# A change to a kernel

A Trainium2 kernel in raw Bass. Each change is traced through the code before it is run; then its result is given, and at the end why.

## The inputs

From the reference program:

~~~python
kernel_name = 'mk_xattn_ffn_d4_seqx_r8_cc85b9'
~~~

The reference program's inputs, by name, type and shape:

~~~text
x: float32 [32, 64, 128]
ctx_1024: float32 [32, 64, 128]
mask_Bx1xSxS2_ik0: int32 [32, 1, 64, 64]
L0_ffn_w1: float32 [512, 128]
L0_ffn_conv_w: float32 [512, 1, 3]
L0_ffn_conv_b: float32 [512]
L0_ffn_w2: float32 [128, 512]
L1_xattn_Wk: float32 [128, 128]
L1_xattn_Wq: float32 [128, 128]
L1_xattn_Wv: float32 [128, 128]
L1_xattn_Wu: float32 [128, 128]
L1_xattn_bu: float32 [128]
L1_ffn_Wg: float32 [128, 8]
L1_ffn_bg: float32 [8]
L1_ffn_W1: float32 [8, 128, 512]
L1_ffn_b1: float32 [8, 512]
L1_ffn_W2: float32 [8, 512, 128]
L1_ffn_b2: float32 [8, 128]
L2_xattn_Wq: float32 [16, 128, 8]
L2_xattn_Wk: float32 [16, 128, 8]
L2_xattn_Wv: float32 [16, 128, 8]
L2_xattn_Wo: float32 [128, 128]
L2_xattn_bo: float32 [128]
L2_ffn_phi: float32 [128, 64, 32]
L2_ffn_W: float32 [64, 128, 128]
L2_ffn_b: float32 [64, 128]
L3_xattn_Wq: float32 [128, 128]
L3_xattn_bq: float32 [128]
L3_xattn_Wk: float32 [128, 128]
L3_xattn_bk: float32 [128]
L3_xattn_Wv: float32 [128, 128]
L3_xattn_bv: float32 [128]
L3_xattn_Wo: float32 [128, 128]
L3_xattn_bo: float32 [128]
L3_ffn_proj_w: float32 [6, 128]
L3_ffn_anchors: float32 [6, 6]
L3_ffn_routing_temp: float32 []
L3_ffn_w1: float32 [6, 128, 64]
L3_ffn_w2: float32 [6, 64, 128]
~~~

## The kernel

This version passes the check below. Parts that the changes do not touch are left out, as marked.

~~~python
from contextlib import ExitStack
import concourse.bass as bass
from concourse import mybir
F32 = mybir.dt.float32
BF16 = mybir.dt.bfloat16
I32 = mybir.dt.int32
ALU = mybir.AluOpType
ACT = mybir.ActivationFunctionType
AX = mybir.AxisListType
B, S, D = 32, 64, 128
N = B * S
T = N // 128
G = 4
TILES = 39
# ... lines 15 to 22 left out
        self.nc, self.name, self.ctx, self.own = nc, name, ExitStack(), []
# ... lines 24 to 38 left out
class Norm:
    def __init__(self, nc, core, st, name, banks, by_quarters=False):
        self.nc, self.core, self.banks, self.by_quarters = nc, core, banks, by_quarters
# ... lines 42 to 54 left out
    def normalise(self, dve, g):
# ... lines 56 to 61 left out
        for t in (4 * g, 4 * g + 1):
            nc.vector.tensor_scalar(xn[:, t, :], x[:, t, :], self.meanvar[:, t, 0:1], self.rstd[:, t:t + 1],
                                    ALU.subtract, ALU.mult).then_inc(self.xn_v, 1)
# ... lines 65 to 67 left out
    def take_v(self, dve, g):
        dve.wait_ge(self.turned_done, g + 1)
        out, own = self.rows(g) if self.by_quarters else (self.core.xnT[:, 512 * g:512 * g + 512], self.banks[g])
# ... lines 71 to 82 left out
    def take_a(self, act, g):
        act.wait_ge(self.turned_done, g + 1)
        out, own = self.rows(g) if self.by_quarters else (self.core.xnT[:, 512 * g:512 * g + 512], self.banks[g])
        self.nc.scalar.activation(out, own, ACT.Copy).then_inc(self.xnT_a, 1)
# ... lines 87 to 93 left out
class Queries:
    def __init__(self, nc, core, st, w, norm, banks, kT, own_values, values, ring):
        self.nc, self.core, self.w, self.norm, self.banks = nc, core, w, norm, banks
# ... lines 97 to 99 left out
    def ask(self, pe, g):
        self.norm.ready(pe, g)
        self.nc.tensor.matmul(self.banks[g], self.w["Wq"][:], self.core.xnT[:, 512 * g:512 * g + 512], start=True, stop=True).then_inc(self.q_made, 1)
# ... lines 103 to 108 left out
    def lay_apart(self, pool):
        nc, T_, DK = self.nc, T, 8
        apart = self.values.rearrange("p (t m b g d) -> p t m b g d", t=T_, m=8, b=2, g=2)
        nc.gpsimd.memset(self.values, 0.0).then_inc(self.zeroed, 1)
        pool.wait_ge(self.zeroed, 1)
        for g in range(2):
            rows = slice(64 * g, 64 * g + 64)
            own = self.own_values[rows].rearrange("p (t b m d) -> p b t m d", b=2, m=8, d=DK)
            for b in range(2):
                nc.gpsimd.tensor_copy(apart[rows, :, :, b, g, :], own[:, b]).then_inc(self.zeroed, 1)
# ... lines 119 to 121 left out
    def lay(self, g, copy):
        apart = self.values.rearrange("p (t m b g d) -> p t m b g d", t=T, m=8, b=2, g=2)
        rows = slice(64 * g, 64 * g + 64)
        own = self.own_values[rows].rearrange("p (t b m d) -> p b t m d", b=2, m=8, d=8)
        for b in range(2):
            copy(apart[rows, :, :, b, g, :], own[:, b]).then_inc(self.zeroed, 1)
    def spread(self, t):
        return spread_heads(self.nc, self.core, self.kT, self.ring[t % 4], t)
def spread_heads(nc, core, kT, out, t):
    own = kT[:, 128 * t:128 * t + 128].unsqueeze(1).broadcast_to([128, 8, 128])
# ... lines 132 to 184 left out
def warp(nc, core):
    ctxT, xnT, R = core.ctxT, core.xnT, 16
    W = S + 1
    costs_dram = nc.dram_tensor("costs", [B, S, S], F32, kind="Internal").ap()
    with Step(nc, "warp") as st:
# ... lines 190 to 225 left out
        core.bit_meanvar = core.gates[:].rearrange("p t e -> p (t e)")[:, 0:2 * T].rearrange("p (t n) -> p t n", n=2)
# ... lines 227 to 244 left out
        quarter = lambda q: slice(32 * q, 32 * q + 32)
        by_head = lambda bank: bank[:].rearrange("p b s -> p (b s)").rearrange("p (q h d) -> p h d q", q=4, h=8)
        by_row = costs_dram.rearrange("(t h) i j -> h i t j", h=2)
        @block.sync
        def _(sp):
# ... lines 250 to 252 left out
            for q in range(4):
                sp.wait_ge(cost_out[q], 32)
                sp.dma_start(mine[quarter(q)], costs_dram[:, R * q:R * q + R, :]).then_inc(cost_in[q], 16)
# ... lines 256 to 260 left out
        def _(pool):
# ... lines 262 to 269 left out
            nc.gpsimd.tensor_tensor(rest[:, 0, :], core.conv_bias[:], core.bias_parts[:], ALU.subtract).then_inc(part_step, 1)
# ... lines 271 to 273 left out
            nc.gpsimd.tensor_tensor(rest[:, 1, :], rest[:, 0, :], parts[:, 0, :], ALU.subtract).then_inc(part_step, 1)
# ... lines 275 to 281 left out
            low, mid = slice(64, 65), slice(32, 33)
# ... lines 283 to 287 left out
            nc.gpsimd.tensor_tensor(core.biases[:], core.biases[:], core.bias16[:], ALU.subtract).then_inc(split_step, 1)
            pool.wait_ge(split_step, 2)
            nc.gpsimd.tensor_copy(core.bias16[mid], core.biases[mid]).then_inc(split_step, 1)
            nc.gpsimd.tensor_copy(core.bias16[low], core.biases[low]).then_inc(split_step, 1)
            pool.wait_ge(split_step, 4)
            nc.gpsimd.tensor_tensor(core.biases[low], core.biases[low], core.bias16[low], ALU.subtract).then_inc(split_step, 1)
            pool.wait_ge(split_step, 5)
            nc.gpsimd.tensor_copy(core.bias16[low], core.biases[low])
        @block.scalar
        def _(act):
            for k in range(2):
                half = slice(1024 * k, 1024 * k + 1024)
                nc.scalar.activation(xsq[:, half], xnT[:, half], ACT.Square).then_inc(xsq_done, 1)
# ... lines 301 to 311 left out
            nc.scalar.activation(cq.rearrange("p q b k -> p b q k"), ctxT[:].rearrange("p (b q k) -> p b q k", q=4, k=16),
                                 ACT.Copy).then_inc(cq_done, 1)
            act.wait_ge(core.loaded["l1"], core.l1["loads"])
            for g in range(G):
                act.wait_ge(part_done, 2 * g + 1)
                nc.scalar.activation(core.l1_asked[:, g, :, 1], by_head(dist_ps[0]), ACT.Copy).then_inc(v_read, 1)
# ... lines 318 to 321 left out
                nc.scalar.activation(by_head_keys[:, g], by_head(dist_ps[1]), ACT.Copy).then_inc(k_read, 1)
            for g in range(G):
                act.wait_ge(keys_turned, g + 1)
                for i in range(2):
                    rows = slice(64 * i, 64 * i + 64)
                    last = nc.scalar.activation(core.l1_values[rows, 8 * g:8 * g + 8, :, i, :],
                                                moved[g % 2][rows].rearrange("p m (b k) -> p b m k", k=16), ACT.Copy)
# ... lines 329 to 338 left out
            nc.scalar.activation(core.biases[:, 2, :], last_bias, ACT.Copy).then_inc(bias_taken, 1)
        @block.tensor
        def _(pe):
            sq = xsq[:].rearrange("p (t h j) -> p t h j", h=2, j=S)
            for k in range(2):
# ... lines 344 to 346 left out
                for t in range(8 * k, 8 * k + 8):
                    for h in range(2):
# ... lines 349 to 351 left out
                        nc.tensor.matmul(o, ctxT[:, tok], xnT[:, tok], start=False, stop=False)
# ... lines 353 to 381 left out
            for n, w in enumerate((core.l3, core.l2)):
                pe.wait_ge(core.loaded[w["name"]], w["loads"])
                of_parity = w["Wv"][:].rearrange("p (m g d) -> p g m d", g=2, d=8)
                for c in range(8):
                    if n or c >= 2:
                        pe.wait_ge(early_taken, 8 * n + c - 1)
                    bank = moved[2 + c % 2][:].rearrange("p k d -> p (k d)")
                    if c < G:
                        last = nc.tensor.matmul(bank, w["Wk"][:], ctxT[:, 512 * c:512 * c + 512], start=True, stop=True)
                    else:
                        for b in range(8):
                            own = ctxT[:, 512 * (c - G) + S * b:512 * (c - G) + S * b + S]
                            for g in range(2):
                                last = nc.tensor.matmul(bank[64 * g:64 * g + 64, 64 * b:64 * b + 64], own, of_parity[:, g], start=True, stop=True)
# ... lines 396 to 421 left out
        def _(dve):
# ... lines 423 to 427 left out
            for k in range(2):
# ... lines 429 to 435 left out
                nc.vector.tensor_tensor(q, q, a, ALU.subtract).then_inc(cost_step, 1)
                dve.wait_ge(cost_step, n + 2)
                nc.vector.scalar_tensor_tensor(r, c, 2.0, r, ALU.subtract, ALU.mult).then_inc(cost_step, 1)
# ... lines 439 to 452 left out
            nc.vector.tensor_scalar(scaled, scaled, ROUND, 1.0, ALU.subtract, ALU.min).then_inc(clipped, 1)
# ... lines 454 to 466 left out
            for i in range(S):
                q, r = divmod(i, R)
                P = quarter(q)
                if r == 0:
                    if q:
                        dve.wait_ge(row_done, i)
                        nc.vector.tensor_copy(table[P, 0, :], table[quarter(q - 1), R, :]).then_inc(border_done, 1)
# ... lines 474 to 495 left out
            nc.vector.tensor_tensor(stops16[:, :, 1:S], running16[:, :, 1:S], running16[:, :, 0:S - 1], ALU.subtract).then_inc(rise_done, 1)
            dve.wait_ge(rise_done, 2)
            for k in range(S):
                q, r = divmod(S - 1 - k, R)
                P = quarter(q)
                if k:
                    dve.wait_ge(exit_done, k)
                if r == R - 1 and q < 3:
                    nc.vector.tensor_copy(entries[P, q, r:r + 1], exits[quarter(q + 1), q + 1, 0:1]).then_inc(carried, 1)
# ... lines 505 to 531 left out
def bit_ffn(nc, core):
    H, C = 512, 4
    x, xn = core.x, core.xn
    with Step(nc, "bit") as st:
# ... lines 536 to 568 left out
        norm = Norm(nc, core, st, "ln2", [bank[:] for bank in up] + [turned[:].rearrange("p b s -> p (b s)")], True)
        asked_done = st.sem("asked_done")
        by_head = lambda bank: bank.rearrange("p (q h d) -> p h d q", q=4, h=8)
# ... lines 572 to 575 left out
        def _(pool):
# ... lines 577 to 579 left out
            for t in range(4, T):
                pool.wait_ge(in_lifted, 5 * (t // 4) + t % 4 + 2)
                nc.gpsimd.tensor_scalar(xs[:, t, :], lifted[:, t, :], ROUND, in_scale[:, t:t + 1], ALU.subtract,
# ... lines 583 to 652 left out
        def _(act):
# ... lines 654 to 658 left out
            def take_in(g):
                act.wait_ge(turned_done, g + 1)
                mine = slice(8 * g, 8 * g + 8)
                nc.scalar.activation(inT[:, 1, mine, :], turned[:], ACT.Copy).then_inc(inT_done, 1)
                nc.scalar.activation(inT[:, 0, mine, 1:S], turned[:, :, 0:S - 1], ACT.Copy).then_inc(inT_done, 1)
                nc.scalar.activation(inT[:, 2, mine, 0:S - 1], turned[:, :, 1:S], ACT.Copy).then_inc(inT_done, 1)
# ... lines 665 to 669 left out
            def take_out(t):
# ... lines 671 to 673 left out
                nc.scalar.activation(wholeT[t % 2][:], wholeT_ps[t % 2][:], ACT.Copy).then_inc(wholeT_taken, 1)
# ... lines 675 to 699 left out
            for g in (0, 2):
                act.wait_ge(asked_done, g + 1)
                nc.scalar.activation(core.l1_asked[:, g, :, 0], by_head(norm.banks[g]), ACT.Copy)
        @block.vector
        def _(dve):
            def normalise(g):
                for t in (4 * g, 4 * g + 1):
                    last = nc.vector.tensor_scalar(xn[:, t, :], x[:, t, :], meanvar[:, t, 0:1], rstd[:, t:t + 1],
                                                   ALU.subtract, ALU.mult)
# ... lines 709 to 724 left out
            def settle(t):
                dve.wait_ge(in_lifted, t + 2)
                nc.vector.tensor_scalar(xs[:, t, :], lifted[:, t, :], ROUND, in_scale[:, t:t + 1], ALU.subtract, ALU.mult).then_inc(xs_done, 1)
# ... lines 728 to 793 left out
def attend(nc, core, name, score, value, output, mix_scale, spread, keys, prepared, next_norm, sets=1, loads=(), read=None,
# ... lines 795 to 798 left out
    with Step(nc, name) as st:
# ... lines 800 to 808 left out
        mix = st.ps("mix", [128, 512])
# ... lines 810 to 817 left out
        both = [bank[:].rearrange("p n s -> p (n s)") for bank in scores]
# ... lines 819 to 826 left out
        def _(pool):
            def spread_keys(t):
                if t >= 4:
                    pool.wait_ge(score_done, t - 3)
                spread(keys[t % 4], t).then_inc(keys_done, 1)
# ... lines 832 to 845 left out
        def _(pe):
# ... lines 847 to 861 left out
            def mix_tile(t):
# ... lines 863 to 866 left out
                for m in range(8):
                    j = m % 4
                    last = nc.tensor.matmul(mix[32 * j:32 * j + 32, 128 * (m // 4):128 * (m // 4) + 128], value(t, m),
                                            probT[t % 2][:, m, :], start=True, stop=True, tile_position=(0, 32 * j))
# ... lines 871 to 896 left out
            for g in range(G):
# ... lines 898 to 902 left out
                if read:
                    norm.ready(pe, g)
                    read(pe, g, mix).then_inc(read_done, 1)
        @block.scalar
        def _(act):
            def take_mix(t):
# ... lines 909 to 911 left out
                nc.scalar.activation(mixedT[t % 2][:].rearrange("p i s -> p (i s)"), mix[:, 0:256], ACT.Copy,
# ... lines 913 to 923 left out
            def take_turned(t, j, ready, done):
# ... lines 925 to 927 left out
                nc.scalar.activation(probT[t % 2][:, 4 * j:4 * j + 4, :], turned[j][:], ACT.Copy).then_inc(done, 1)
# ... lines 929 to 952 left out
            if on_act:
                act.wait_ge(read_done, G)
                on_act(act, mix)
        @block.vector
        def _(dve):
# ... lines 958 to 1017 left out
            if on_dve:
                dve.wait_ge(read_done, G)
                on_dve(dve, mix)
# ... lines 1021 to 1023 left out
def l1_attention(nc, core, loads):
    H = 8
    wu, asked, values = core.l1["Wu"], core.l1_asked, core.l1_values
    normed = (core.xn[:].rearrange("p t d -> p (t d)"), core.xnT[:])
    ring = [normed[p // 2][:, 1024 * (p % 2):1024 * (p % 2) + 1024] for p in range(4)]
    def score(out, own, t):
        own = own.rearrange("p (j h s) -> p h j s", j=2, h=H)
# ... lines 1031 to 1040 left out
    def route_group(pe, g, bank):
        if g == 0:
            pe.wait_ge(core.loaded["gate"], 32)
        for t in range(4 * g, 4 * g + 4):
            last = nc.tensor.matmul(bank[:, 8 * t:8 * t + 128], core.xnT[:, 128 * t:128 * t + 128],
                                    core.Wg[:].unsqueeze(1).broadcast_to([128, 16, 8]), start=True, stop=True)
        return last
    def take_gates(dve, bank):
        nc.vector.tensor_tensor(core.gates[:], bank[:, 0:8 * T].rearrange("p (t e) -> p t e", e=8),
# ... lines 1050 to 1059 left out
def choose_two(nc, st, dve, act_half, done, logits, first, weights, E):
# ... lines 1061 to 1086 left out
    nc.vector.tensor_tensor(share[:, 0], top[:, 0], top[:, 1], ALU.subtract).then_inc(act_half[0], 1)
# ... lines 1088 to 1101 left out
    core.moe_w1, core.moe_w2 = room("w1", [128, E, F]), room("w2", [128, E, C * D])
    core.sums = room("sums", [128, 2, 128], BF16)
    core.count, core.block_no, core.lane, core.spare_row = room("count", [128, 128]), room("block_no", [128, 2 * T]), room("lane", [128, 1]), room("spare_row", [128, TILES])
    core.moe_in = life.enter_context(nc.semaphore("moe_in"))
# ... lines 1106 to 1108 left out
def moe(nc, core):
    E, F, C, M = 8, 512, 4, 2 * T
    a, x, xn, xnT = core.a, core.x, core.xn, core.xnT
# ... lines 1112 to 1114 left out
    with Step(nc, "expert") as st:
# ... lines 1116 to 1135 left out
        given = [xnT[:, 128 * r:128 * r + 128] for r in range(RING)]
# ... lines 1137 to 1144 left out
        gap_done, exp_done, either_done, rank_done = st.sem("gap_done"), st.sem("exp_done"), st.sem("either_done"), st.sem("rank_done")
# ... lines 1146 to 1155 left out
        flat = lambda bank: bank[:].rearrange("p c s -> p (c s)")
        norm = Norm(nc, core, st, "ln4", [up[0][:], up[1][:], flat(turned[0]), flat(turned[1])])
        values, ring = core.l1_keys[:].rearrange("p g j h k q -> p (g j h k q)"), core.l1_values[:].rearrange("p b q i k -> p (b q i k)")
        core.l2_values, core.l2_ring = values, [ring[:, 1024 * n:1024 * n + 1024] for n in range(4)]
        core.l2_queries = queries = Queries(nc, core, st, core.l2, norm, [bank[:] for bank in moved + down], core.early[:, 0:N],
# ... lines 1161 to 1181 left out
        def _(pool):
# ... lines 1183 to 1198 left out
            queries.spread(0).then_inc(first_keys, 1)
# ... lines 1200 to 1297 left out
        def _(act):
            act.wait_ge(gap_done, 1)
            nc.scalar.activation(share[:, 1], share[:, 0], ACT.Exp).then_inc(exp_done, 1)
            act.wait_ge(core.moe_in, 112)
            for q in range(4):
                act.wait_ge(equal_done, q + 1)
                nc.scalar.activation(rows[:, 8 * q:8 * q + 8, 1, :], equals[:, 8 * q:8 * q + 8, :], ACT.Copy,
# ... lines 1305 to 1310 left out
            def take_hidden(i):
# ... lines 1312 to 1314 left out
                nc.scalar.activation(hiddenT[i % 2], turned[i % 2][:], ACT.Copy).then_inc(hiddenT_done, 1)
            def prepare_side(n):
# ... lines 1317 to 1319 left out
                nc.scalar.activation(side(k, t), core.ident[:], ACT.Copy, scale=share[:, 3 - k, t:t + 1]).then_inc(side_done, 1)
# ... lines 1321 to 1329 left out
            queries.lay(0, lambda out, own: nc.scalar.activation(out, own, ACT.Copy))
# ... lines 1331 to 1344 left out
        def _(dve):
# ... lines 1346 to 1365 left out
            nc.vector.tensor_tensor(share[:, 0], top[:, 1], top[:, 0], ALU.subtract).then_inc(gap_done, 1)
# ... lines 1367 to 1371 left out
            done(nc.vector.tensor_tensor(starts[:], ends[:], tiles[:], ALU.subtract))
# ... lines 1373 to 1394 left out
            high, low = row_ps[:, 0:TILES], row_ps[:, TILES:2 * TILES]
            done(nc.vector.tensor_scalar(second[:], high, 128.0, None, ALU.mult))
            done(nc.vector.tensor_tensor(held[:], second[:], low, ALU.add))
# ... lines 1398 to 1487 left out
def l3_attention(nc, core):
    E = 6
    def code_group(pe, g, bank):
        if g == 0:
            pe.wait_ge(core.loaded["code"], core.code_loads)
        for t in range(4 * g, 4 * g + 4):
            last = nc.tensor.matmul(bank[:, E * t:E * t + 20 * E], core.xnT[:, 128 * t:128 * t + 128],
                                    core.code_w[:].unsqueeze(1).broadcast_to([128, 20, E]), start=True, stop=True)
        return last
    def take_codes(act, bank):
        nc.scalar.activation(core.code[:], bank[:, 0:T * E].rearrange("p (t e) -> p t e", e=E), ACT.Tanh, scale=1.0 / 0.3)
    head_attention(nc, core, "l3", core.l3, False, core.l3_queries, "ln7", read=code_group, on_act=take_codes)
def soft_moe(nc, core):
    a = core.a
    I, SC, P4 = 8, 256, 4
    with Step(nc, "soft") as st:
# ... lines 1504 to 1506 left out
        spread = [core.l3_ring[:].rearrange("p (t s) -> p t s", t=T), st.sb("spread1", [128, T, SC])]
        comb = core.l3_values[:].rearrange("p (t s) -> p t s", t=T)
        combT = st.sb("combT", [128, 2, T, 128])
# ... lines 1510 to 1512 left out
        low = st.sb("low", [128, 2, SC])
# ... lines 1514 to 1517 left out
        outs = [st.sb(f"outs{n}", [128, 2, 2, 2, D]) for n in range(3)]
        acc = st.sb("acc", [128, T, D])
        own = st.sb("own", [128, I, T])
        neg = st.sb("neg", [128, I, T])
        gap = st.sb("gap", [128, I, T])
# ... lines 1523 to 1525 left out
        slot_ps = [st.ps(f"slot_ps{h}", [128, 2, SC]) for h in range(2)]
        turn_ps = [st.ps(f"turn_ps{n}", [128, 2, 2, 128]) for n in range(2)]
        expert_ps = [st.ps(f"expert_ps{c}", [128, 2, 2, D]) for c in range(2)]
        mix_ps = st.ps("mix_ps", [128, 4, D])
        swap_ps = st.ps("swap_ps", [128, 2, SC])
        W_in = [st.sem(f"W_in{p}") for p in range(2)]
        logit_done, logit_taken = st.sem("logit_done"), st.sem("logit_taken")
        high_step, tall_done, tall_swapped, peak_done = (st.sem("high_step"), st.sem("tall_done"), st.sem("tall_swapped"),
                                                         st.sem("peak_done"))
        own_done, neg_done, gap_done, scale_done = st.sem("own_done"), st.sem("neg_done"), st.sem("gap_done"), st.sem("scale_done")
# ... lines 1536 to 1538 left out
        turn_done, turn_taken = st.sem("turn_done"), st.sem("turn_taken")
        slot_done, slot_taken = st.sem("slot_done"), st.sem("slot_taken")
        expert_done, expert_taken = st.sem("expert_done"), st.sem("expert_taken")
        mix_done, added = st.sem("mix_done"), st.sem("added")
        token_step, put_done = st.sem("token_step"), st.sem("put_done")
        flat = lambda bank: bank[:].rearrange("p a b -> p (a b)")
        flat4 = lambda bank: bank[:].rearrange("p a b s -> p (a b s)")
        norm = Norm(nc, core, st, "ln6", [flat4(turn_ps[0]), flat4(turn_ps[1]), flat(slot_ps[0]), flat(slot_ps[1])])
        kept = core.l1_asked[:].rearrange("p g h j k q -> p (g h j k q)")
        core.l3_queries = queries = Queries(nc, core, st, core.l3, norm, [flat(swap_ps), flat4(expert_ps[0]), flat4(expert_ps[1]), flat(mix_ps)],
                                            kept[:, 0:N], kept[:, N:2 * N], core.l3_values[:], [core.l3_ring[:, 1024 * n:1024 * n + 1024] for n in range(4)])
# ... lines 1550 to 1555 stand in the diff
                if i >= 2:
                    sp.wait_ge(expert_done, 16 * (i - 1))
                    sp.wait_ge(expert_taken, 16 * (i - 1))
                for c in range(2):
                    sp.dma_start(W[i % 2][:, 4 * c:4 * c + 4, :], a["soft_W"][2 * i + c]).then_inc(W_in[i % 2], 16)
                    sp.dma_start(bias[i % 2][:, c, :], a["soft_b_rows"][2 * i + c]).then_inc(W_in[i % 2], 16)
# ... lines 1562 to 1578 stand in the diff
                pe.wait_ge(tall_done, j + 1)
                if j:
                    pe.wait_ge(peak_done, j)
                nc.tensor.matmul(swap_ps[:, 0, :], core.halves[:], tall[:], start=True, stop=True).then_inc(tall_swapped, 1)
            def swap_part(j):
                pe.wait_ge(part_done, j + 1)
                if j:
                    pe.wait_ge(total_done, j)
                nc.tensor.matmul(swap_ps[:, 1, :], core.halves[:], part[:], start=True, stop=True).then_inc(part_swapped, 1)
            def turn(i, k):
# ... lines 1589 to 1591 left out
                for c in range(2):
                    for tt in range(2):
                        last = nc.tensor.transpose(turn_ps[k % 2][:, c, tt, :], comb[:, 2 * k + tt, 128 * c:128 * c + 128],
                                                   core.ident[:])
                last.then_inc(turn_done, 1)
            def fill_slots(i, g):
                u = 8 * i + g
                pe.wait_ge(share_done, 4 * i + g // 2 + 1)
                if g:
                    pe.wait_ge(slot_taken, u)
                else:
                    pe.wait_ge(logit_taken, min(8 * i + 16, 8 * I))
                    if 1 <= i < I - 1:
                        pe.wait_ge(high_step, 7 * i + 14)
                for tt in range(2):
                    t = 2 * g + tt
                    for h in range(2):
                        rows = slice(64 * h, 64 * h + 64)
                        last = nc.tensor.matmul(slot_ps[h][:, tt, :], core.xn[rows, t, :], spread[i % 2][rows, t, :],
                                                start=True, stop=True)
                last.then_inc(slot_done, 1)
            def experts(i, g, c):
# ... lines 1614 to 1616 left out
                pe.wait_ge(slot_taken, u + 1)
                if u:
                    pe.wait_ge(expert_taken, 2 * u - 1 + c)
                for h in range(2):
                    for tt in range(2):
                        for j in range(4):
                            last = nc.tensor.matmul(expert_ps[c][32 * j:32 * j + 32, h, tt, :],
                                                    slots[u % 3][:, h, tt, 128 * c + 32 * j:128 * c + 32 * j + 32],
                                                    W[i % 2][:, 4 * c + j, :], start=True, stop=True, tile_position=(0, 32 * j))
                last.then_inc(expert_done, 1)
            def mix(i, g):
                u = 8 * i + g
                pe.wait_ge(expert_taken, 2 * u + 2)
                pe.wait_ge(turn_taken, 8 * i + g + 1)
                if u:
# ... lines 1632 to 1641 stand in the diff
            for k in range(8):
                logits(0, k)
            logits(1, 0)
            logits(1, 1)
            swap_tall(0)
            for k in range(2, 8):
                logits(1, k)
            turn(0, 0)
            turn(0, 1)
            swap_part(0)
            for k in range(2, 7):
                turn(0, k)
            for i in range(I):
                ahead = i + 1 < I
                if i:
                    experts(i - 1, 7, 0)
                    experts(i - 1, 7, 1)
                    mix(i - 1, 6)
                    swap_part(i)
                if i and ahead:
# ... lines 1662 to 1682 stand in the diff
            norm.turn(pe, 0)
            mix(I - 1, 7)
            norm.turn(pe, 1)
            queries.ask(pe, 0)
            norm.turn(pe, 2)
            pe.wait_ge(expert_taken, 16 * I)
            queries.ask(pe, 1)
            norm.turn(pe, 3)
            queries.ask(pe, 2)
            pe.wait_ge(added, 8 * I)
            queries.ask(pe, 3)
        @block.scalar
        def _(act):
            def take_logits(j, k):
# ... lines 1697 to 1703 stand in the diff
            def take_slots(i, g):
                u = 8 * i + g
                act.wait_ge(slot_done, u + 1)
                if u >= 3:
                    act.wait_ge(expert_done, 2 * u - 4)
                for h in range(2):
                    last = nc.scalar.activation(slots[u % 3][:, h], slot_ps[h][:], ACT.Copy)
                last.then_inc(slot_taken, 1)
# ... lines 1712 to 1726 stand in the diff
                nc.scalar.activation(spread[j % 2][:, quarter(k), :], spread[j % 2][:, quarter(k), :], ACT.Exp).then_inc(exp_done, 1)
            for k in range(8):
                take_logits(0, k)
            exp_comb(0, 0)
            exp_comb(0, 1)
            take_logits(1, 0)
            take_logits(1, 1)
            exp_comb(0, 2)
            exp_spread(0, 0)
            exp_comb(0, 3)
            exp_spread(0, 1)
            take_logits(1, 2)
            take_logits(1, 3)
            exp_spread(0, 2)
            exp_spread(0, 3)
            for k in range(4, 8):
                take_logits(1, k)
            for i in range(I):
                ahead = i + 1 < I
                if i and ahead:
                    take_logits(i + 1, 0)
                    take_logits(i + 1, 1)
                for k in range(7):
                    if i and ahead and k + 2 < 8:
                        take_logits(i + 1, k + 2)
                    take_turned(i, k)
                for g in range(8):
                    take_slots(i, g)
                    if g == 0:
                        take_turned(i, 7)
                    if ahead:
# ... lines 1758 to 1767 stand in the diff
                    elif g == 6:
                        norm.shift_rows(act, 0)
            norm.deviate(act, 1)
            norm.shift_rows(act, 1)
            norm.take_a(act, 0)
            norm.deviate(act, 2)
            norm.shift_rows(act, 2)
            norm.take_a(act, 1)
            norm.deviate(act, 3)
# ... lines 1777 to 1780 left out
        def _(pool):
            def lower(j, k):
                pool.wait_ge(peak_done, j + 1)
                pool.wait_ge(comb_done, 4 * j + k + 1)
                nc.gpsimd.tensor_tensor(spread[j % 2][:, quarter(k), :], spread[j % 2][:, quarter(k), :], wide(peak),
                                        ALU.subtract).then_inc(low_done, 1)
            def share(j, k):
                pool.wait_ge(inv_done, j + 1)
                nc.gpsimd.tensor_tensor(spread[j % 2][:, quarter(k), :], spread[j % 2][:, quarter(k), :], wide(inv),
# ... lines 1790 to 1804 left out
            pool.wait_ge(turn_done, 8 * I)
            queries.lay_apart(pool)
            for t in range(4):
                queries.spread(t)
        @block.vector
        def _(dve):
            def heighten(j, k, own):
                if k == 1:
                    if j:
                        dve.wait_ge(tall_done, j)
                    nc.vector.tensor_tensor(high[:], spread[j % 2][:, 0:2, :], own, ALU.max).then_inc(high_step, 1)
                elif k:
                    dve.wait_ge(high_step, 7 * j + k - 1)
                    nc.vector.tensor_tensor(high[:], high[:], own, ALU.max).then_inc(high_step, 1)
# ... lines 1819 to 1834 stand in the diff
                    dve.wait_ge(neg_done, j + 1)
                    nc.vector.tensor_tensor(gap[:, j, :], neg[:, j, :], neg[:, j - 1, :], ALU.subtract).then_inc(gap_done, 1)
                else:
                    nc.vector.tensor_copy(neg[:, 0, :], own[:, 0, :]).then_inc(neg_done, 1)
            def take_peak(j):
                dve.wait_ge(tall_swapped, j + 1)
                if j:
                    dve.wait_ge(low_done, 4 * j)
                nc.vector.tensor_tensor(peak[:], tall[:], swap_ps[:, 0, :], ALU.max).then_inc(peak_done, 1)
            def lower_first(k):
                dve.wait_ge(peak_done, 1)
                dve.wait_ge(comb_done, k + 1)
                nc.vector.tensor_tensor(spread[0][:, quarter(k), :], spread[0][:, quarter(k), :], wide(peak),
                                        ALU.subtract).then_inc(low_done, 1)
            def share_first():
                dve.wait_ge(inv_done, 1)
                nc.vector.tensor_tensor(spread[0][:, quarter(0), :], spread[0][:, quarter(0), :], wide(inv),
                                        ALU.mult).then_inc(share_done, 1)
            def add_up(j, k):
                dve.wait_ge(exp_done, 4 * j + k + 1)
                for m in range(2):
                    here = spread[j % 2][:, 4 * k + 2 * m:4 * k + 2 * m + 2, :]
# ... lines 1857 to 1860 left out
                    elif k == 0:
                        nc.vector.tensor_tensor(low[:], dve_first[-1], here, ALU.add).then_inc(sum_step, 1)
                    else:
                        dve.wait_ge(sum_step, 7 * j + 2 * k + m - 1)
                        nc.vector.tensor_tensor(low[:], low[:], here, ALU.add).then_inc(sum_step, 1)
                if k == 3:
# ... lines 1867 to 1869 left out
                    nc.vector.tensor_tensor(part[:], low[:, 0, :], low[:, 1, :], ALU.add).then_inc(part_done, 1)
# ... lines 1871 to 1877 left out
            def take_experts(i, g, c):
# ... lines 1879 to 1882 left out
                nc.vector.tensor_tensor(outs[u % 3][:, c].rearrange("p h t d -> p (h t) d"),
                                        expert_ps[c][:].rearrange("p h t d -> p (h t) d"),
                                        bias[i % 2][:, c, :].unsqueeze(1).broadcast_to([128, 4, D]),
                                        ALU.add).then_inc(expert_taken, 1)
            def add(i, g):
                u = 8 * i + g
                dve.wait_ge(mix_done, u + 1)
                if i == 0:
                    nc.vector.tensor_copy(acc[:, 2 * g:2 * g + 2, :], mix_ps[:, 0:2, :]).then_inc(added, 1)
                else:
# ... lines 1893 to 1895 left out
                    for tt in range(2):
                        t = 2 * g + tt
                        last = nc.vector.scalar_tensor_tensor(acc[:, t, :], acc[:, t, :], scale[:, i, t:t + 1],
                                                              mix_ps[:, tt, :], ALU.mult, ALU.add)
# ... lines 1900 to 1922 left out
            for k in range(8):
                survey(0, k)
            conclude(0)
            take_peak(0)
            lower_first(0)
            lower_first(1)
            survey(1, 0)
            lower_first(2)
            add_up(0, 0)
            survey(1, 1)
            lower_first(3)
            add_up(0, 1)
            survey(1, 2)
            add_up(0, 2)
            survey(1, 3)
            add_up(0, 3)
            invert(0)
            share_first()
            survey(1, 4)
            survey(1, 5)
            for i in range(I):
                ahead = i + 1 < I
                if i:
                    take_experts(i - 1, 7, 0)
                    take_experts(i - 1, 7, 1)
# ... lines 1948 to 1967 stand in the diff
                    take_experts(i, g - 1, 1)
                    if i == 0 and g == 1:
                        conclude(1)
                    if g >= 2:
                        add(i, g - 2)
                    if not ahead and g >= 3:
                        put(g - 3)
                    if not ahead and g in (4, 6):
                        survey_rows(range(2 * g - 8, 2 * g - 4))
# ... lines 1977 to 1982 stand in the diff
                if i == 0:
                    add_up(1, 3)
            take_experts(I - 1, 7, 0)
            take_experts(I - 1, 7, 1)
            survey_rows(range(8, 10))
            add(I - 1, 6)
            put(5)
            survey_rows(range(10, 12))
            norm.variances(dve, 2)
# ... lines 1992 to 2002 left out
def code_moe(nc, core):
    E, HID, K, P, AHEAD = 6, 64, 6, 3, 12
    x, xnT = core.x, core.xnT
    there = lambda t: 0 <= t < T
    with Step(nc, "codex") as st:
        code, dot, logits = core.code, st.sb("dot", [128, T, E]), st.sb("logits", [128, T, E])
        both = st.sb("both", [128, T, E, K])
# ... lines 2010 to 2016 left out
        gap_done, half_done, route_done = st.sem("gap_done"), st.sem("half_done"), st.sem("route_done")
# ... lines 2018 to 2030 left out
        def _(pe):
            def raise_tile(t):
                if t >= 4:
                    pe.wait_ge(hidden_done, t - 3)
                nc.tensor.matmul(up[t % 4][:, 0:E * HID], xnT[:, 128 * t:128 * t + 128], core.code_w1[:], start=True, stop=True).then_inc(up_done, 1)
# ... lines 2036 to 2058 left out
        def _(dve):
# ... lines 2060 to 2069 left out
            nc.vector.tensor_scalar(logits[:], dot[:], 6.0, half[:, 0:1], ALU.subtract, ALU.mult).then_inc(step, 1)
            dve.wait_ge(step, 6)
            first = core.first6[:].unsqueeze(1).broadcast_to([128, T, E])
            share.append(choose_two(nc, st, dve, (gap_done, half_done), route_done, logits, first, core.code_route[:], E))
# ... lines 2074 to 2087 left out
        def _(act):
# ... lines 2089 to 2091 left out
            def take(t):
# ... lines 2093 to 2095 left out
                nc.scalar.activation(hiddenT[t % 2][:], turned[t % 2][:, 0:P, :], ACT.Copy).then_inc(hiddenT_done, 1)
            for t in range(6):
                bend(t)
            act.wait_ge(gap_done, 1)
# ... lines 2100 to 2105 left out
def prepare(nc, core, sb, load):
    a = core.a
    core.columns, core.batch_of = sb("columns", [128, S]), sb("batch_of", [128, 2, T])
    load("ways", core.columns[:], a["columns"])
    load("ways", core.batch_of[:], a["batch_of"])
    core.bit_mean = sb("bit_mean", [128, 2])
    core.tap_w = sb("tap_w", [128, 3, 512])
    core.bit_w2 = sb("bit_w2", [128, 512], BF16)
    core.bias_parts = sb("bias_parts", [65, 512], BF16)
    core.ones16 = sb("ones16", [65, 128], BF16)
    core.bias16 = sb("bias16", [65, 3, D], BF16)
    core.Wg, core.bg = sb("Wg", [128, 8]), sb("bg", [128, 8])
    core.first8, core.gates = sb("first8", [128, 8]), sb("gates", [128, T, 8])
# ... lines 2119 to 2140 left out
    core.head_of = sb("head_of", [128, 8])
    load("head_of", core.head_of[:], a["head_of"])
    core.mask = sb("mask", [128, T, S], I32)
    core.mask_bias = sb("mask_bias", [128, T * S], BF16)
# ... lines 2145 to 2149 left out
    core.parity, core.tile_of = sb("parity", [128, 2]), sb("tile_of", [128, 4])
    load("l1", core.parity[:], a["parity"])
    load("l1", core.tile_of[:], a["tile_of"])
    core.l1_xq = core.xnT[:].rearrange("p (q b k) -> p q b k", q=4, k=16)
    core.code_loads = 16 * 6
    core.code_w, core.code_temp = sb("code_w", [128, 6]), sb("code_temp", [128, 1])
    core.code_w1, core.code_w2 = sb("code_w1", [128, 384]), sb("code_w2", [128, 3, D])
    core.anchors, core.first6 = sb("anchors", [128, 6, 6]), sb("first6", [128, 6])
    core.code_route, core.code = sb("code_route", [128, T, 6]), sb("code", [128, T, 6])
# ... lines 2159 to 2162 left out
    core.halves = sb("halves", [128, 128])
    core.phi = sb("phi", [128, 16, 128])
    load("halves", core.halves[:], a["halves"])
    load("phi", core.phi[:], a["soft_phi"].rearrange("c d s -> d c s"))
def layout(v):
# ... lines 2168 to 2203 left out
    for key in ("l2", "l3"):
        apart = np.zeros((4, 2, 2, 8, 2, 2, D), np.float32)
        heads = np.asarray(out[f"{key}_Wo"]).reshape(2, 4, 2, 8, D)
        for b in range(2):
            apart[:, b, :, :, b, :, :] = heads.transpose(1, 2, 3, 0, 4)
        out[f"{key}_Wo_apart"] = apart.reshape(128, 2, 2, D)
# ... lines 2210 to 2215 left out
    pair, quarter = np.arange(4)[:, None, None], np.arange(4)[:, None]
# ... lines 2217 to 2237 left out
def build(nc, a):
    core = Core()
    with ExitStack() as life:
        def sb(name, shape, dt=F32):
            return life.enter_context(nc.sbuf_tensor(name, shape, dt))
        core.x = sb("x_tok", [128, T, D])
        core.xflat = core.x[:].rearrange("p t d -> p (t d)")
        core.xn = sb("xn_tok", [128, T, D])
        core.xnT = sb("xnT", [128, N])
        core.ctxT = sb("ctxT", [128, N])
        core.ident = sb("ident", [128, 128])
        core.ones = sb("ones", [128, 128])
        core.eps = sb("eps", [128, 1])
        core.gathered = [life.enter_context(nc.semaphore(f"gathered{r}")) for r in range(8)]
        core.scattered = [life.enter_context(nc.semaphore(f"scattered{r}")) for r in range(8)]
        core.a = a
        core.loaded = {}
# ... lines 2255 to 2263 left out
        core.ident16 = sb("ident16", [128, 128], BF16)
        loads.append((core.ident16[:], a["ident16"], core.loaded["consts"]))
        core.zero = sb("zero", [128, 1])
        loads.append((core.zero[:], a["zero"], core.loaded["consts"]))
        core.consts_count = 80
        load("ctxT", core.ctxT[:], a["ctxT"])
        prepare(nc, core, sb, load)
        core.kept_life, core.l1_life = ExitStack(), ExitStack()
        core.l1_asked = core.kept_life.enter_context(nc.sbuf_tensor("l1_asked", [128, G, 8, 2, 16, 4], F32))
        core.kept_in = life.enter_context(nc.semaphore("kept_in"))
        core.kept_dram = nc.dram_tensor("kept", [128, 2 * N], F32, kind="Internal").ap()
        core.early = core.l1_life.enter_context(nc.sbuf_tensor("early", [128, 2 * N], F32))
        core.l1_keys = core.l1_life.enter_context(nc.sbuf_tensor("l1_keys", [128, G, 2, 8, 16, 4], F32))
        core.l1_values = core.l1_life.enter_context(nc.sbuf_tensor("l1_values", [128, B, 4, 2, 16], F32))
        early = sum(sem in [core.loaded[n] for n in ("x", "consts", "ctxT", "ways")] for dst, src, sem in loads)
        core.first_loads, core.late = loads[:early], loads[early:]
# ... lines 2280 to 2297 left out
        Step.ended.extend(core.loaded[n].num for n in ("ctx", "bit", "taps", "bias", "biases"))
# ... lines 2299 to 2325 left out
~~~

## The check

Each version is built for the chip and then run in the instruction-level simulator with its race detector on. The run must end, and the outputs must be finite and agree with the reference within bounds. A version can fail by a data race, a semaphore race, a deadlock, NaN or inf, wrong values, a read of memory that it has not written, or a refusal by the build. The simulator fills memory that was never written with NaN and refuses most reads of bytes that still belong to an earlier tile.

## Change 1, to the kernel above

~~~diff
--- before.py
+++ after.py
@@ -1550,6 +1550,10 @@
         block = st.block()
         quarter = lambda k: slice(4 * k, 4 * k + 4)
         wide = lambda v: v[:].unsqueeze(1).broadcast_to([128, 4, SC])
+        apart = [bank[:].rearrange("p h t d -> p h (t d)") for bank in expert_ps]
+        logit_bank = lambda j, k: apart[k % 2] if j >= 2 and k % 4 >= 2 else slot_ps[k % 2][:]
+        neg_by = lambda j, k: j + 1 if j < 2 else 4 * (j - 2) + k + 3
+        gap_by = lambda j: j if j < 2 else 4 * (j - 1) + 1
         @block.sync
         def _(sp):
             for i in range(I):
@@ -1562,17 +1566,22 @@
         @block.tensor
         def _(pe):
             def logits(j, k):
-                if k >= 2:
+                if j >= 2:
+                    if k >= 4:
+                        pe.wait_ge(logit_taken, 8 * j + k - 3)
+                        if k >= 5:
+                            pe.wait_ge(high_step, 7 * j + k - 4)
+                    elif k >= 2:
+                        pe.wait_ge(expert_taken, 16 * (j - 2) + 15 + k - 2)
+                    else:
+                        pe.wait_ge(slot_taken, 8 * (j - 1))
+                elif k >= 2:
                     pe.wait_ge(logit_taken, 8 * j + k - 1)
-                    if j >= 2 and k >= 3:
-                        pe.wait_ge(high_step, 7 * j + k - 2)
-                elif j >= 2:
-                    pe.wait_ge(slot_taken, 8 * (j - 1))
                 elif j == 1:
                     pe.wait_ge(logit_taken, 8)
                 for tt in range(2):
                     t = 2 * k + tt
-                    last = nc.tensor.matmul(slot_ps[k % 2][:, tt, :], core.xnT[:, 128 * t:128 * t + 128],
+                    last = nc.tensor.matmul(logit_bank(j, k)[:, tt, :], core.xnT[:, 128 * t:128 * t + 128],
                                             phi[:, 2 * j:2 * j + 2, :], start=True, stop=True)
                 last.then_inc(logit_done, 1)
             def swap_tall(j):
@@ -1632,10 +1641,10 @@
                     pe.wait_ge(added, u)
                 for tt in range(2):
                     for c in range(2):
-                        for h in range(2):
-                            last = nc.tensor.matmul(mix_ps[64 * h:64 * h + 64, tt, :],
-                                                    combT[:, c, 2 * g + tt, 64 * h:64 * h + 64], outs[u % 3][:, c, h, tt, :],
-                                                    start=(c == 0), stop=(c == 1))
+                        for j in range(4):
+                            last = nc.tensor.matmul(mix_ps[32 * j:32 * j + 32, tt, :],
+                                                    combT[:, c, 2 * g + tt, 32 * j:32 * j + 32], outs[u % 3][:, c, j // 2, tt, :],
+                                                    start=(c == 0), stop=(c == 1), tile_position=(0, 32 * j))
                 last.then_inc(mix_done, 1)
             pe.wait_ge(core.loaded["phi"], 16)
             pe.wait_ge(core.loaded["halves"], 16)
@@ -1662,21 +1671,24 @@
                     logits(i + 1, 0)
                     logits(i + 1, 1)
                 if i:
-                    mix(i - 1, 7)
                     for k in range(7):
                         if ahead and k + 2 < 8:
                             logits(i + 1, k + 2)
                         turn(i, k)
                 fill_slots(i, 0)
+                if i:
+                    mix(i - 1, 7)
                 turn(i, 7)
+                if i and ahead:
+                    swap_tall(i + 1)
                 for g in range(1, 8):
+                    fill_slots(i, g)
                     experts(i, g - 1, 0)
-                    if g == (1 if i else 2) and ahead:
-                        swap_tall(i + 1)
-                    fill_slots(i, g)
                     experts(i, g - 1, 1)
                     if g >= 2:
                         mix(i, g - 2)
+                    if g == 2 and not i:
+                        swap_tall(1)
             experts(I - 1, 7, 0)
             experts(I - 1, 7, 1)
             mix(I - 1, 6)
@@ -1697,7 +1709,7 @@
                 act.wait_ge(logit_done, 8 * j + k + 1)
                 if j >= 2 and k == 0:
                     act.wait_ge(slot_done, 8 * (j - 1))
-                nc.scalar.activation(spread[j % 2][:, 2 * k:2 * k + 2, :], slot_ps[k % 2][:], ACT.Copy).then_inc(logit_taken, 1)
+                nc.scalar.activation(spread[j % 2][:, 2 * k:2 * k + 2, :], logit_bank(j, k), ACT.Copy).then_inc(logit_taken, 1)
             def take_turned(i, k):
                 act.wait_ge(turn_done, 8 * i + k + 1)
                 nc.scalar.activation(combT[:, :, 2 * k:2 * k + 2, :], turn_ps[k % 2][:], ACT.Copy).then_inc(turn_taken, 1)
@@ -1712,15 +1724,16 @@
             def exp_comb(j, k):
                 if j == 0:
                     act.wait_ge(own_done, 2 * k + 2)
-                elif k == 0:
-                    act.wait_ge(neg_done, j + 1)
-                    act.wait_ge(turn_done, 8 * j)
+                else:
+                    act.wait_ge(neg_done, neg_by(j, k))
+                    if k == 0:
+                        act.wait_ge(turn_done, 8 * j)
                 for t in range(4 * k, 4 * k + 4):
                     last = nc.scalar.activation(comb[:, t, :], spread[j % 2][:, t, :], ACT.Exp, bias=(neg if j else own)[:, j, t:t + 1],
                                                 accum_out=sums[:, j, t:t + 1])
                 last.then_inc(comb_done, 1)
             def exp_gap(j):
-                act.wait_ge(gap_done, j)
+                act.wait_ge(gap_done, gap_by(j))
                 nc.scalar.activation(scale[:, j, :], gap[:, j, :], ACT.Exp).then_inc(scale_done, 1)
             def exp_spread(j, k):
                 act.wait_ge(low_done, 4 * j + k + 1)
@@ -1758,10 +1771,11 @@
                         h = g if i else g - 1
                         if 0 <= h < 4:
                             exp_comb(i + 1, h)
-                        if h == 0:
+                        if h == (4 if i else 0):
                             exp_gap(i + 1)
-                        if 2 <= h < 6:
-                            exp_spread(i + 1, h - 2)
+                        low = h - 3 if i else h - 2
+                        if 0 <= low < 4:
+                            exp_spread(i + 1, low)
                     elif g == 5:
                         norm.begin()
                         norm.deviate(act, 0)
@@ -1819,16 +1833,26 @@
             def survey(j, k):
                 here = spread[j % 2][:, 2 * k:2 * k + 2, :]
                 dve.wait_ge(logit_taken, 8 * j + k + 1)
-                if j >= 2:
-                    heighten(j, k, slot_ps[k % 2][:])
                 nc.vector.tensor_reduce(own[:, j, 2 * k:2 * k + 2], here, AX.X, ALU.max, negate=True).then_inc(own_done, 1)
                 if j < 2:
                     heighten(j, k, here)
-            def conclude(j):
+            def survey_slots(j, k):
+                dve.wait_ge(logit_taken, 8 * j + k + 1)
+                heighten(j, k, logit_bank(j, k))
+            def survey_tokens(j, k):
+                survey(j, 2 * k)
+                survey(j, 2 * k + 1)
+                dve.wait_ge(own_done, 8 * j + 2 * k + 2)
+                nc.vector.tensor_tensor(neg[:, j, quarter(k)], neg[:, j - 1, quarter(k)], own[:, j, quarter(k)], ALU.min).then_inc(neg_done, 1)
+                dve.wait_ge(neg_done, neg_by(j, k))
+                nc.vector.tensor_tensor(gap[:, j, quarter(k)], neg[:, j, quarter(k)], neg[:, j - 1, quarter(k)], ALU.subtract).then_inc(gap_done, 1)
+            def heighten_last(j):
                 dve.wait_ge(high_step, 7 * j + 7)
                 if j:
                     dve.wait_ge(tall_swapped, j)
                 nc.vector.tensor_tensor(tall[:], high[:, 0, :], high[:, 1, :], ALU.max).then_inc(tall_done, 1)
+            def conclude(j):
+                heighten_last(j)
                 dve.wait_ge(own_done, 8 * j + 8)
                 if j:
                     nc.vector.tensor_tensor(neg[:, j, :], neg[:, j - 1, :], own[:, j, :], ALU.min).then_inc(neg_done, 1)
@@ -1948,20 +1972,20 @@
                     add(i - 1, 6)
                     invert(i)
                 if i and ahead:
-                    survey(i + 1, 0)
-                    survey(i + 1, 1)
+                    for k in range(8):
+                        survey_slots(i + 1, k)
+                    heighten_last(i + 1)
                 if i:
                     add(i - 1, 7)
                 if i and ahead:
-                    for k in range(2, 8):
-                        survey(i + 1, k)
-                    conclude(i + 1)
+                    survey_tokens(i + 1, 0)
+                    take_peak(i + 1)
                 if not ahead:
                     invert_tokens()
                 for g in range(1, 8):
                     take_experts(i, g - 1, 0)
-                    if g == (1 if i else 2) and ahead:
-                        take_peak(i + 1)
+                    if g == 2 and not i:
+                        take_peak(1)
                     if i == 0 and g == 1:
                         survey(1, 6)
                         survey(1, 7)
@@ -1977,6 +2001,8 @@
                         norm.variances(dve, g // 2 - 2)
                     if not ahead and g in (5, 7):
                         norm.normalise(dve, g // 2 - 2)
+                    if i and ahead and g < 4:
+                        survey_tokens(i + 1, g)
                     h = g if i else g - 1
                     if ahead and h >= 4:
                         add_up(i + 1, h - 4)
~~~

### Trace

1. Hunks in order.
 - Names: `apart` views both `expert_ps` banks as [128,2,256]; `logit_bank`, `neg_by` and `gap_by` are new.
 - `logits`: j >= 2 now rotates over four banks, with new waits on `logit_taken`, `high_step` and `expert_taken`.
 - `mix`: four 32-column tiles replace two 64-column ones, in `mix_ps`.
 - PE loop: `mix(i-1,7)` goes after `fill_slots(i,0)`, `swap_tall` moves, and `fill_slots(i,g)` goes ahead of `experts(i,g-1,0)`.
 - ACT: `take_logits` source bank, per-quarter `neg_done` waits, `exp_gap` at g = 4, `exp_spread` one step later for i >= 1.
 - DVE: `survey_slots` and `survey_tokens` are new, and `heighten_last` is taken out of `conclude`; for j >= 2 `neg` and `gap` are written by quarter.
 - DVE loop: new placement of those calls and of `take_peak`.

2. Shapes and banks. `expert_ps[c]` is [128,2,2,128] fp32, 2 KiB, so `apart[c]` is [128,2,256], matching `slot_ps[h]`. For j >= 2, k = 0..7 uses slot0, slot1, apart0, apart1, slot0, slot1, apart0, apart1. `heighten` reads at most one PSUM tensor, with `high` or `spread` as the other, so its operands are legal on VectorE.

3. Is each first use of a bank ordered? Take i = 1, j = 2.
 - k = 0,1 wait `slot_taken` >= 8, so all eight slot groups of step 0 have been read.
 - k = 2 waits `expert_taken` >= 15, which is `take_experts(0,7,0)`, the last reader of `expert_ps[0]`.
 - k = 3 waits 16, the reader of `expert_ps[1]`.
 - At j = 7, k = 2 waits 16*5+15 = 95, which is `take_experts(5,7,0)`. The constant holds.

4. Is each second use ordered? k = 4 waits `logit_taken` >= 8j+1. Does DVE also read bank k = 0? `heighten` does nothing at k = 0, and at k = 1 it reads tiles 0:2 from `spread`, so ACT is the only reader. k = 5 waits `high_step` >= 7j+1, the DVE read of bank k = 1; k = 6 waits 7j+2; k = 7 waits 7j+3. ACT and DVE never read one bank together, because `survey_slots` waits `logit_taken` for that k.

5. Who protects the banks afterwards? `fill_slots(i,0)` waits `logit_taken` >= 8i+16 and `high_step` >= 7i+14 for 1 <= i < 7. These cover every reader of step i+1's logits in slot and apart banks alike. `experts(i,0,c)` follows on PE. For i = 7 there are no logits; `experts(6,7,0)` has already waited `slot_taken` >= 56.

6. `mix` arithmetic. Token columns 32j..32j+31 belong to half j // 2, as in `outs[...][:, c, j // 2, tt, :]`. Output partitions 32j match `tile_position=(0, 32 * j)`. Does a start bit destroy an open group? The Trainium skill's PSUM page says a first matmul clears its bank × written quadrants. In quadrant j the order is tt0 c0, tt0 c1, tt1 c0, tt1 c1, so tt0 is finished before tt1 clears. Other quadrants are independent, and column tiles may share a bank. Correct values.

7. Late `mix(i-1,7)`: does step i overwrite `combT` beneath it? It reads tiles 14 and 15. `take_turned(i,k)` for k <= 6 writes tiles 0..13, whose readers `mix(i-1,0..6)` came earlier on PE. Tiles 14 and 15 are written after `turn_done` 8i+8, and `turn(i,7)` comes after the mix; the TensorE page gives matmuls completion in program order. No overlap.

8. Does the late mix deadlock with DVE? For i = 1, `mix(0,7)` needs `expert_taken` 16, `turn_taken` 8 and `added` 7, all earlier on DVE and ACT. DVE runs `survey_slots(2,0..7)`, `heighten_last(2)`, then `add(0,7)`. The surveys need only logits, which precede the mix on PE. `fill_slots(1,0)` needs high_step 21 and `share_done` 5; `invert(1)` is already past on DVE. The Pool loop order is left out. The take_experts wait at 1879-1882 is also left out; its three `outs` buffers need only a mix three groups older, which this order supplies.

9. `swap_tall`. For i = 1, `swap_tall(2)` needs `tall_done` 3, from `heighten_last(2)`, and `peak_done` 2, from the previous `take_peak(1)`. `take_peak(2)` comes after `add(0,7)` and `survey_tokens(2,0)`, and PE reaches the swap after `turn(1,7)`, whose ACT partners do not need it. Can the swap hit `swap_ps` while `invert(1)` reads its other half? `tall_done` 3 comes from DVE after `invert(1)`, so that read is over.
 At i = 0, DVE stops in `take_peak(1)` between `take_experts(0,1,0)` and `(0,1,1)`. PE runs `experts(0,1,1)` (expert_taken 2 present), `mix(0,0)` (expert_taken 2, turn_taken 1), then the swap. It proceeds.

10. Counters. `neg_done` is 1, then 2, then four per j: j = 2 k = 0 gives 3, k = 3 gives 6; j = 3 k = 0 gives 7, equal to 4*1+0+3. `gap_done` is 1 after j = 1, 5 after j = 2, 25 after j = 7, equal to 4*6+1. `own_done` 8j+2k+2 for j = 2, k = 0 is 18, the two reductions after 16. Only DVE increments these, and same-engine reads of `own` and `neg` wait, as the VectorE page demands. `neg[:, j-1]` was waited for before the preceding gap.

11. In-place writes on `spread`. Could Pool's `lower(j,k)` overtake `survey_tokens(j,k)`? It waits `comb_done` 4j+k+1, whose exponentials wait `neg_by(j,k)`, which follows both reductions of that quarter. `heighten` at k = 1 ends before `peak_done`. Closed by the chain through `exp_comb`.

12. Progress inside g for i >= 1. ACT g = 1 waits for survey_tokens(i+1,1) on DVE g = 1, behind `take_experts(i,0,*)`. PE supplies those once `fill_slots(i,1)` sees `slot_taken` 8i+1, already given at ACT g = 0. ACT g = 4 `exp_gap` needs DVE g = 3. DVE g = 4 `add_up(i+1,0)` needs ACT g = 3; DVE g = 7 needs ACT g = 6, whose `fill_slots(i,6)` follows `mix(i,3)`, wanting `added` 8i+3 from DVE g = 4. Every dependency points backwards.

13. Earlier `fill_slots(i,g)`: it waits `slot_taken` u, and `take_slots` u waits `expert_done` 2u-4, three groups back, matching `slots[u%3]`. The integer `low` is local to the ACT body; no printed ACT line uses the buffer of that name. `add` uses `scale[i]`, produced at g = 4 of the step before.

14. Weighing. No printed line leaves a reader unordered or a count wrong. The riskiest access is logits written into `expert_ps`, closed on entry by `expert_taken` 16(j-2)+15+k-2 and on exit by the `fill_slots(i,0)` waits. Remaining doubt lies in the Pool loop and the omitted waits of `turn`, `take_experts` and `invert`. The forecast is that the version passes.

Verdict before the run: it passes the check (chance of passing: 86 in 100).

### Result

The version passed the check. It also gave the right result on a Trainium2 chip.

## Why change 1 passed

A near version failed with a data race:

~~~text
PsumBankConflict: PSUM bank conflict (core 0): Activation READ(soft_slot_ps0) and the earlier PE WRITE(soft_slot_ps0) both use PSUM bank 0, partitions 0-31, and nothing orders them: the earlier instruction is PE instruction #2660 and engine Activation is only synchronized with PE instructions through #2648.
Prior Instruction I-9386 :  PE Matmult out=[dt.float32@soft_slot_ps0_set+256:[[512, 128], [1, 256]]] in=[dt.float32@phi_set+512:[[2048, 128], [1, 256]], dt.float32@xnT_set+1152:[[2048, 128], [1, 128]]] start_tensor_calc=True stop_tensor_calc=True tile_size=(128, 128) tile_position=(0, 0)  update:S[soft_logit_done]++1
[cut]
~~~

From that version to this one:

~~~diff
--- before.py
+++ after.py
@@ -1710,5 +1710,5 @@
                 if j >= 2 and k == 0:
                     act.wait_ge(slot_done, 8 * (j - 1))
-                nc.scalar.activation(spread[j % 2][:, 2 * k:2 * k + 2, :], slot_ps[k % 2][:], ACT.Copy).then_inc(logit_taken, 1)
+                nc.scalar.activation(spread[j % 2][:, 2 * k:2 * k + 2, :], logit_bank(j, k), ACT.Copy).then_inc(logit_taken, 1)
             def take_turned(i, k):
                 act.wait_ge(turn_done, 8 * i + k + 1)
~~~

The weak point is the new rotation of logits for j >= 2. PE writes, and both readers read, the bank chosen by `logit_bank(j, k)`: slot 0, slot 1, expert 0, expert 1, then the same again.

PE refills a bank four logits later, so for k = 4 it waits only `logit_taken` >= 8j+1, the release of k = 0. That suffices only if ACT copies k = 2 from the expert bank. `take_logits` does so by reading `logit_bank(j, k)`.

The near version read `slot_ps[k % 2][:]`. In its message, `phi_set+512` is j = 2, and `xnT_set+1152` is t = 9, so k = 4, tt = 1, written to `soft_slot_ps0`. The unordered ACT read is k = 2: its `logit_done` wait of 19 covers PE only through k = 2, while PE's wait of 17 covers only k = 0. The read of k = 0 is released by that wait, and the read of k = 4 itself waits for the PE write. No semaphore separates them.

The deciding rule, that two engines on one PSUM bank and quadrant must be ordered, stands in the message and in the Trainium skill's PSUM page. The page puts the chip's result of such an overlap at an error status and wrong read data. The near version on a chip: not run.

The trace in hindsight. The forecast was right. Steps 2 to 5 decided it: the four-bank order, the entry waits, the reuse waits 8j+k-3 and 7j+k-4, and the exit waits all recount correctly. They rely on ACT reading the bank PE wrote, which step 1 only names as "`take_logits` source bank".

Step 13 is false for one case: "produced at g = 4 of the step before". `scale[:, 1, :]` comes from `exp_gap(1)` at i = 0, where h = g - 1 = 0, so g = 1; g = 4 holds from `scale[:, 2, :]` on.

Step 8 assumes what the left-out `take_experts` wait needs, and step 9 places a read of `swap_ps` inside the left-out `invert`. The pass settles these doubts, and the Pool loop, for the check.

To carry over. When a PSUM rotation grows from two banks to four and its reuse wait is loosened to match, check that every writer and every reader selects the bank by the same function of the indices.
